# Reordering the Vector engine's activation-quantisation and SwiGLU product instructions within each pipelined step

A Trainium2 kernel in raw Bass, reviewed for correctness before it was run.

## The reference

~~~python
import numpy as np
import jax
import jax.numpy as jnp
def _softmax(x, axis=-1):
    return jax.nn.softmax(x, axis=axis)
def _gelu(x):
    return jax.nn.gelu(x, approximate=True)
def _silu(x):
    return jax.nn.silu(x)
def _sigmoid(x):
    return jax.nn.sigmoid(x)
def _layernorm(x, axis=-1, eps=1e-05):
    m = jnp.mean(x, axis=axis, keepdims=True)
    v = jnp.var(x, axis=axis, keepdims=True)
    return (x - m) / jnp.sqrt(v + eps)
def _scatter_add(tgt, idx, src, axis=0):
    return tgt.at[idx].add(src)
def _segment_sum(src, seg, n):
    return jax.ops.segment_sum(src, seg, n)
kernel_name = 'mk_prb_d1_jaxref_r4_01b6f6'
def setup_inputs(seed: int=0):
    np.random.seed(seed)
    _w = jnp.asarray
    def _L0_attn_setup():
        import jax, jax.numpy as jnp
        import numpy as np
        import math
        HIDDEN = 256
        HEADS = 8
        HEAD = HIDDEN // HEADS
        B, S = (2, 512)
        SCALE_BASE = 128
        EPS = 1e-05
        def _xpos(x, downscale=False):
            d = x.shape[-1]
            s = x.shape[-2]
            half = d // 2
            scale_vec = (jnp.arange(0, d, 2, dtype=jnp.float32) + 0.4 * d) / (1.4 * d)
            pos = jnp.arange(s, dtype=jnp.float32)
            scale = scale_vec[None, :] ** (pos[:, None] / SCALE_BASE)
            inv_freq = 1.0 / 10000.0 ** (jnp.arange(half, dtype=jnp.float32) / half)
            ang = pos[:, None] * inv_freq[None, :]
            sin, cos = (jnp.sin(ang), jnp.cos(ang))
            if downscale:
                scale = 1.0 / scale
            sinp = jnp.repeat(sin * scale, 2, axis=-1)
            cosp = jnp.repeat(cos * scale, 2, axis=-1)
            x1, x2 = (x[..., ::2], x[..., 1::2])
            rot = jnp.stack([-x2, x1], axis=-1).reshape(x.shape)
            return x * cosp + rot * sinp
        def _gammas(h):
            return 1.0 - jnp.exp(jnp.linspace(math.log(1.0 / 32), math.log(1.0 / 128), h)).astype(jnp.float32)
        key = jax.random.key(seed)
        ks = jax.random.split(key, 6)
        X = jax.random.normal(ks[0], (B, S, HIDDEN), dtype=jnp.float32)
        W_Q = jax.random.normal(ks[1], (HEADS, HIDDEN, HEAD), dtype=jnp.float32) / HIDDEN
        W_K = jax.random.normal(ks[2], (HEADS, HIDDEN, HEAD), dtype=jnp.float32) / HIDDEN
        W_V = jax.random.normal(ks[3], (HEADS, HIDDEN, HEAD), dtype=jnp.float32) / HIDDEN
        W_G = jax.random.normal(ks[4], (HIDDEN, HIDDEN), dtype=jnp.float32) / HIDDEN
        W_O = jax.random.normal(ks[5], (HIDDEN, HIDDEN), dtype=jnp.float32) / HIDDEN
        gn_weight = jnp.ones((HIDDEN,), dtype=jnp.float32)
        gn_bias = jnp.zeros((HIDDEN,), dtype=jnp.float32)
        return dict(X=X, W_Q=W_Q, W_K=W_K, W_V=W_V, W_G=W_G, W_O=W_O, gn_weight=gn_weight, gn_bias=gn_bias)
    _L0_attn_in = _L0_attn_setup()
    def _L0_ffn_setup():
        import jax, jax.numpy as jnp
        import numpy as np
        BLOCK = 16
        _GRID = jnp.array([0.0, 0.5, 1.0, 1.5, 2.0, 3.0, 4.0, 6.0], dtype=jnp.float32)
        _MID = jnp.array([0.25, 0.75, 1.25, 1.75, 2.5, 3.5, 5.0], dtype=jnp.float32)
        def fp4_quant_dequant(x):
            shape = x.shape
            xb = x.reshape(shape[:-1] + (shape[-1] // BLOCK, BLOCK))
            scale = jnp.max(jnp.abs(xb), axis=-1, keepdims=True) / 6.0
            scale = jnp.maximum(scale, jnp.float32(1e-12))
            xn = xb / scale
            idx = jnp.searchsorted(_MID, jnp.abs(xn))
            q = _GRID[idx] * jnp.sign(xn) * scale
            return q.reshape(shape)
        def fp4_linear(x, w):
            xq = fp4_quant_dequant(x)
            wq = fp4_quant_dequant(w)
            return jnp.einsum('bsk,nk->bsn', xq, wq)
        key = jax.random.key(seed)
        k1, k2, k3, k4 = jax.random.split(key, 4)
        H, I = (256, 704)
        x = jax.random.normal(k1, (4, 1024, H), dtype=jnp.float32)
        w_gate = jax.random.normal(k2, (I, H), dtype=jnp.float32) * 0.02
        w_up = jax.random.normal(k3, (I, H), dtype=jnp.float32) * 0.02
        w_down = jax.random.normal(k4, (H, I), dtype=jnp.float32) * 0.02
        return {'x': x, 'w_gate': w_gate, 'w_up': w_up, 'w_down': w_down}
    _L0_ffn_in = _L0_ffn_setup()
    _d = {'L0_attn_X': _L0_attn_in['X'], 'L0_attn_W_Q': _L0_attn_in['W_Q'], 'L0_attn_W_K': _L0_attn_in['W_K'], 'L0_attn_W_V': _L0_attn_in['W_V'], 'L0_attn_W_G': _L0_attn_in['W_G'], 'L0_attn_W_O': _L0_attn_in['W_O'], 'L0_attn_gn_weight': _L0_attn_in['gn_weight'], 'L0_attn_gn_bias': _L0_attn_in['gn_bias'], 'L0_ffn_w_gate': _L0_ffn_in['w_gate'], 'L0_ffn_w_up': _L0_ffn_in['w_up'], 'L0_ffn_w_down': _L0_ffn_in['w_down']}
    _x0 = _d['L0_attn_X']
    _d['L0_attn_X'] = jax.random.normal(jax.random.fold_in(jax.random.key(seed), 1), (8, 1024, 256), dtype=_x0.dtype)
    del _x0
    return _d
def reference(L0_attn_X, L0_attn_W_Q, L0_attn_W_K, L0_attn_W_V, L0_attn_W_G, L0_attn_W_O, L0_attn_gn_weight, L0_attn_gn_bias, L0_ffn_w_gate, L0_ffn_w_up, L0_ffn_w_down):
    def _L0_attn_ref(X, W_Q, W_K, W_V, W_G, W_O, gn_weight, gn_bias):
        import jax, jax.numpy as jnp
        import numpy as np
        import math
        HIDDEN = 256
        HEADS = 8
        HEAD = HIDDEN // HEADS
        B, S = (2, 512)
        SCALE_BASE = 128
        EPS = 1e-05
        def _xpos(x, downscale=False):
            d = x.shape[-1]
            s = x.shape[-2]
            half = d // 2
            scale_vec = (jnp.arange(0, d, 2, dtype=jnp.float32) + 0.4 * d) / (1.4 * d)
            pos = jnp.arange(s, dtype=jnp.float32)
            scale = scale_vec[None, :] ** (pos[:, None] / SCALE_BASE)
            inv_freq = 1.0 / 10000.0 ** (jnp.arange(half, dtype=jnp.float32) / half)
            ang = pos[:, None] * inv_freq[None, :]
            sin, cos = (jnp.sin(ang), jnp.cos(ang))
            if downscale:
                scale = 1.0 / scale
            sinp = jnp.repeat(sin * scale, 2, axis=-1)
            cosp = jnp.repeat(cos * scale, 2, axis=-1)
            x1, x2 = (x[..., ::2], x[..., 1::2])
            rot = jnp.stack([-x2, x1], axis=-1).reshape(x.shape)
            return x * cosp + rot * sinp
        def _gammas(h):
            return 1.0 - jnp.exp(jnp.linspace(math.log(1.0 / 32), math.log(1.0 / 128), h)).astype(jnp.float32)
        b, s, _ = X.shape
        h, _, dv = W_V.shape
        Q = _xpos(jnp.einsum('bse,hed->bhsd', X, W_Q))
        K = _xpos(jnp.einsum('bse,hed->bhsd', X, W_K), downscale=True)
        V = jnp.einsum('bse,hed->bhsd', X, W_V)
        gam = _gammas(h)
        n = jnp.arange(s)
        diff = n[:, None] - n[None, :]
        mask = diff >= 0
        D = jnp.where(mask[None], gam[:, None, None] ** jnp.where(mask, diff, 0)[None].astype(jnp.float32), 0.0)
        scores = jnp.einsum('bhsd,bhtd->bhst', Q, K) * D[None]
        Y = jnp.einsum('bhst,bhtv->bhsv', scores, V)
        Y = jnp.transpose(Y, (0, 2, 1, 3))
        mu = Y.mean(-1, keepdims=True)
        var = Y.var(-1, keepdims=True)
        Yn = ((Y - mu) / jnp.sqrt(var + EPS)).reshape(b, s, h * dv) * gn_weight + gn_bias
        gate = X @ W_G
        gate = gate * jax.nn.sigmoid(gate)
        return gate * Yn @ W_O
    def _L0_ffn_ref(x, w_gate, w_up, w_down):
        import jax, jax.numpy as jnp
        import numpy as np
        BLOCK = 16
        _GRID = jnp.array([0.0, 0.5, 1.0, 1.5, 2.0, 3.0, 4.0, 6.0], dtype=jnp.float32)
        _MID = jnp.array([0.25, 0.75, 1.25, 1.75, 2.5, 3.5, 5.0], dtype=jnp.float32)
        def fp4_quant_dequant(x):
            shape = x.shape
            xb = x.reshape(shape[:-1] + (shape[-1] // BLOCK, BLOCK))
            scale = jnp.max(jnp.abs(xb), axis=-1, keepdims=True) / 6.0
            scale = jnp.maximum(scale, jnp.float32(1e-12))
            xn = xb / scale
            idx = jnp.searchsorted(_MID, jnp.abs(xn))
            q = _GRID[idx] * jnp.sign(xn) * scale
            return q.reshape(shape)
        def fp4_linear(x, w):
            xq = fp4_quant_dequant(x)
            wq = fp4_quant_dequant(w)
            return jnp.einsum('bsk,nk->bsn', xq, wq)
        gate = fp4_linear(x, w_gate)
        y = fp4_linear(x, w_up)
        h = jax.nn.silu(gate) * y
        return fp4_linear(h, w_down)
    x = L0_attn_X
    xn = _layernorm(x, axis=-1)
    x = x + _L0_attn_ref(xn, L0_attn_W_Q, L0_attn_W_K, L0_attn_W_V, L0_attn_W_G, L0_attn_W_O, L0_attn_gn_weight, L0_attn_gn_bias) + _L0_ffn_ref(xn, L0_ffn_w_gate, L0_ffn_w_up, L0_ffn_w_down)
    return x
_drawn_inputs = setup_inputs
def setup_inputs(seed=0):
    import zlib
    import numpy as np
    out = dict(_drawn_inputs(seed))
    spreads = {'L0_attn_gn_weight': (1.0, 0.6), 'L0_attn_gn_bias': (0.0, 0.8)}
    factors = {'L0_attn_W_Q': 8.0,
     'L0_attn_W_K': 8.0,
     'L0_attn_W_V': 8.0,
     'L0_attn_W_G': 8.0,
     'L0_attn_W_O': 8.0}
    for name, (base, spread) in spreads.items():
        noise = np.random.default_rng([zlib.crc32(name.encode()), seed]).standard_normal(out[name].shape)
        drawn = base * np.exp(spread * noise) if base else spread * noise
        out[name] = jnp.asarray(drawn.astype(out[name].dtype))
    for name, factor in factors.items():
        out[name] = (out[name] * factor).astype(out[name].dtype)
    return out
~~~

## The kernel before

This version passed the check below.

Parts that the change does not touch are left out, as marked.

~~~python
import math
from contextlib import ExitStack
import numpy as np
import concourse.bass as bass
from concourse import mybir
F32 = mybir.dt.float32
F16 = mybir.dt.float16
BF16 = mybir.dt.bfloat16
F32R = mybir.dt.float32r
ALU = mybir.AluOpType
ACT = mybir.ActivationFunctionType
AX_X = mybir.AxisListType.X
P = 128
B, S, D = 8, 1024, 256
H, HD = 8, 32
G = 2
HG = H // G
F = 704
FH = F // 2
CHUNKS = S // P
TILES = B * CHUNKS
KD = D // P
KF = -(-F // P)
FL = F - (KF - 1) * P
NW = 2 * F // P
BLOCK = 16
SLOTS = 8
EPS = 1e-5
SCALE_BASE = 128
GROW = 2.0**22 * 16 / 15
LEAST = 2.0**22 * (1 + 2.0**-7)
DOWN = 1 - 2.0**-23
def tables():
# ... lines 34 to 46 left out
    causal = np.tile((np.arange(P)[None, :] >= np.arange(P)[:, None])[:, None, :], (1, G, 1))
    return dict(cos=by_chunk(cos), sin=by_chunk(sin), causal=causal.reshape(P, G * P), ident=np.eye(P))
def block_kernel(nc, x, w_q, w_k, w_v, w_g, w_o, gn_w, gn_b, w_gate, w_up, w_down, cos_d, sin_d,
# ... lines 50 to 52 left out
    with ExitStack() as ctx:
        def sb(name, shape, dt=F32):
            return ctx.enter_context(nc.sbuf_tensor(name, shape, dt))
        def sem(name):
            return ctx.enter_context(nc.semaphore(name))
# ... lines 58 to 83 left out
        NBW = (NW * D + KD * F) // BLOCK
# ... lines 85 to 91 left out
        x_shift = sb("x_shift", [P, 1])
        xn = sb("xn", [P, 2, D])
        x_max = sb("x_max", [P, D // BLOCK])
        x_scale = sb("x_scale", [P, D // BLOCK])
        x_inv = sb("x_inv", [P, D // BLOCK])
# ... lines 97 to 117 left out
        zT = sb("zT", [P, KD, P])
        silu = sb("silu", [P, 2, FH])
        h = sb("h", [P, F])
        h_max = sb("h_max", [P, F // BLOCK])
# ... lines 122 to 131 left out
        bank0 = ctx.enter_context(nc.psum_tensor("bank0", [P, 512], F32))
        bank1 = ctx.enter_context(nc.psum_tensor("bank1", [P, 512], F32))
        quad = ctx.enter_context(nc.psum_tensor("quad", [P, HG, 512], F32))
        bank6 = ctx.enter_context(nc.psum_tensor("bank6", [P, 512], F32))
        bank7 = ctx.enter_context(nc.psum_tensor("bank7", [P, 512], F32))
# ... lines 137 to 139 left out
        b_gate = [bank[2], bank[4]]
        b_up = [bank[3], bank[5]]
        b_hT = [bank[2], bank[3]]
        b_out = bank[4]
# ... lines 144 to 166 left out
        x_shifted = stage("x_shifted")
        x_scaled = stage("x_scaled", 4)
        x_round = stage("x_round", 3)
        xT_low = stage("xT_low")
        rope = stage("rope", 2)
# ... lines 172 to 174 left out
        z_mul = stage("z_mul")
        h_mul = stage("h_mul", 2)
        h_scaled = stage("h_scaled", 4)
        h_round = stage("h_round", 3)
# ... lines 179 to 183 left out
        h_divided = stage("h_divided")
        x_normed = stage("x_normed")
        x_abs = stage("x_abs")
        xT_high = stage("xT_high")
# ... lines 188 to 193 left out
        affine = stage("affine", KD)
        silus = stage("silus", 2)
        h_abs = stage("h_abs")
        hT_high = stage("hT_high", 2)
# ... lines 198 to 212 left out
        def step_upto(name, i):
            return upto(name, i + 2)
        def exists(n):
            return 0 <= n < TILES
        def blocks(ap):
            return ap.rearrange("p (b k) -> p b k", k=BLOCK)
        def heads(ap):
# ... lines 220 to 241 left out
        def _(sp):
# ... lines 243 to 251 left out
            def step(i):
                if exists(i - 1):
                    sp.wait_ge(summed, upto("summed", i - 1))
                    if i >= 2:
# ... lines 256 to 258 left out
                    load(i + AHEAD)
            tile, rest = divmod(F, P)
            load(0)
            sp.dma_start(raw_gu[:, 0:4, :], tiles_of(w_gate, 0, 4 * P)).then_inc(w_landed[0], 16)
            sp.dma_start(raw_gu[:, 4:tile, :], tiles_of(w_gate, 4 * P, tile * P)).then_inc(w_landed[1], 16)
            sp.dma_start(raw_gu[0:rest, tile, :], w_gate[tile * P:F, :]).then_inc(w_landed[1], 16)
            sp.dma_start(raw_gu[rest:P, tile, :], w_up[0:P - rest, :]).then_inc(w_landed[1], 16)
            sp.dma_start(raw_gu[:, tile + 1:8, :], tiles_of(w_up, P - rest, 8 * P - F)).then_inc(w_landed[1], 16)
            load(1)
            sp.dma_start(raw_gu[:, 8:NW, :], tiles_of(w_up, 8 * P - F, F)).then_inc(w_landed[2], 16)
            load(2)
            for r in range(KD):
                sp.dma_start(raw[:, NW * D + r * F:NW * D + (r + 1) * F],
                             w_down[r * P:(r + 1) * P, :]).then_inc(w_landed[GU_PARTS + r], 16)
            for n in range(3, AHEAD):
                load(n)
            for i in range(TILES + 1):
                step(i)
            sp.wait_ge(stored, upto("stored", TILES - 1))
        @block.gpsimd
        def _(pool):
            pool.memset(power[:], -0.5).then_inc(cleared, 1)
            pool.memset(moments[:], 1.0).then_inc(cleared, 1)
            pool.memset(state[:], 0.0).then_inc(cleared, 1)
            pool.wait_ge(cleared, 3)
            def step(i):
                pool.wait_ge(var_ready, step_upto("var_ready", i))
                if exists(i + 1):
                    pool.wait_ge(x_normed, upto("x_normed", i + 1))
                pool.tensor_tensor(rstd[:], var_eps[:], power[:], ALU.pow).then_inc(rstd_ready, 1)
                if exists(i):
                    pool.wait_ge(rope, upto("rope", i))
                    pool.tensor_tensor(qk[:], qk_cos[:], qk_sin[:], ALU.add).then_inc(rope_add, 1)
                    pool.wait_ge(h_scaled, upto("h_scaled", i))
                    pool.tensor_tensor(blocks(h_quot[:]), blocks(h[:]), spread(h_inv[:]),
                                       ALU.mult).then_inc(h_divided, 1)
                if exists(i + 2):
                    pool.wait_ge(x_scaled, upto("x_scaled", i + 2))
                    pool.tensor_tensor(blocks(x_quot[:]), blocks(xn[:, i % 2, :]), spread(x_inv[:]),
                                       ALU.mult).then_inc(x_divided, 1)
            def divide(n):
                cols, scales = PARTS[n], slice(PARTS[n].start // BLOCK, PARTS[n].stop // BLOCK)
                pool.wait_ge(w_scaled[n], 4)
                pool.tensor_tensor(blocks(raw[:, cols]), blocks(raw[:, cols]), spread(w_inv[:, scales]),
                                   ALU.mult).then_inc(w_divided, 1)
            def round_off(n):
                cols, at = PARTS[n], slice(PARTS[n].start // BLOCK, PARTS[n].stop // BLOCK)
                pool.wait_ge(w_abs, n + 1)
                pool.tensor_scalar(w_magic[:, cols], w_magic[:, cols], LEAST, None, ALU.max).then_inc(w_rounded[n], 1)
                pool.wait_ge(w_rounded[n], 1)
                pool.tensor_tensor(raw[:, cols], raw[:, cols], w_magic[:, cols], ALU.add).then_inc(w_rounded[n], 1)
                pool.wait_ge(w_rounded[n], 2)
                pool.tensor_tensor(w_grid[:, cols], raw[:, cols], w_magic[:, cols],
                                   ALU.subtract).then_inc(w_rounded[n], 1)
                pool.wait_ge(w_rounded[n], 3)
                pool.tensor_tensor(blocks(raw[:, cols]), blocks(w_grid[:, cols]), spread(w_scale[:, at]),
                                   ALU.mult).then_inc(w_rounded[n], 1)
            step(-2)
            divide(0)
            step(-1)
            divide(1)
            divide(2)
            pool.wait_ge(qkvg_high, 1)
            pool.tensor_tensor(w_qkvg_lo[:], w_qkvg[:], w_qkvg_hi[:].bitcast(F32), ALU.subtract).then_inc(qkvg_low, 1)
            divide(3)
            divide(4)
            round_off(3)
            for i in range(TILES + 1):
                step(i)
        @block.vector
        def _(dve):
            def bounds(n):
                return PARTS[n], slice(PARTS[n].start // BLOCK, PARTS[n].stop // BLOCK)
            def scale(*parts):
                for n in parts:
                    cols, at = bounds(n)
                    dve.wait_ge(w_landed[n], 16 * PART_LOADS[n])
                    dve.tensor_reduce(w_inv[:, at], blocks(raw[:, cols]), AX_X, ALU.max,
                                      apply_absolute_value=True).then_inc(w_scaled[n], 1)
                for n in parts:
                    cols, at = bounds(n)
                    dve.wait_ge(w_scaled[n], 1)
                    dve.tensor_scalar(w_scale[:, at], w_inv[:, at], 1.0 / 6.0, 1e-12,
                                      ALU.mult, ALU.max).then_inc(w_scaled[n], 1)
                for n in parts:
                    cols, at = bounds(n)
                    dve.wait_ge(w_scaled[n], 2)
                    dve.reciprocal(w_inv[:, at], w_scale[:, at]).then_inc(w_scaled[n], 1)
                for n in parts:
                    cols, at = bounds(n)
                    dve.wait_ge(w_scaled[n], 3)
                    dve.tensor_scalar(w_inv[:, at], w_inv[:, at], DOWN, None, ALU.mult).then_inc(w_scaled[n], 1)
            def round_off(*parts):
                for n in parts:
                    cols, at = bounds(n)
                    dve.wait_ge(w_abs, n + 1)
                    dve.scalar_tensor_tensor(raw[:, cols], w_magic[:, cols], LEAST, raw[:, cols],
                                             ALU.max, ALU.subtract).then_inc(w_rounded[n], 2)
                for n in parts:
                    cols, at = bounds(n)
                    dve.wait_ge(w_rounded[n], 2)
                    dve.scalar_tensor_tensor(w_grid[:, cols], w_magic[:, cols], LEAST, raw[:, cols],
                                             ALU.max, ALU.subtract).then_inc(w_rounded[n], 1)
                for n in parts:
                    cols, at = bounds(n)
                    dve.wait_ge(w_rounded[n], 3)
                    dve.tensor_tensor(blocks(raw[:, cols]), blocks(w_grid[:, cols]), spread(w_scale[:, at]),
                                      ALU.mult).then_inc(w_rounded[n], 1)
            def low_parts(n):
                for k, (hi, lo, src) in enumerate(weight_groups(n)):
                    dve.wait_ge(w_high, sum(PART_GROUPS[:n]) + k + 1)
                    dve.tensor_tensor(lo, src, hi.bitcast(F32), ALU.subtract).then_inc(w_low, 1)
            def centre_values():
                dve.wait_ge(c_landed, 16 * CONSTS)
                w_val = lambda k: heads(w_qkvg[:, k, 2 * D:3 * D])
                for k in range(KD):
                    dve.tensor_reduce(v_total[:, k * H:(k + 1) * H], w_val(k), AX_X, ALU.add).then_inc(v_centred, 1)
                for k in range(KD):
                    dve.wait_ge(v_centred, k + 1)
                    dve.scalar_tensor_tensor(w_val(k), spread(v_total[:, k * H:(k + 1) * H], HD), -1.0 / HD, w_val(k),
                                             ALU.mult, ALU.add).then_inc(v_centred, 1)
            def step(i):
                here, last, ahead = exists(i), exists(i - 1), exists(i + 2)
                u = i % CHUNKS
                if ahead:
                    dve.wait_ge(x_stats, upto("x_stats", i + 2, 1))
                    if i == -2:
                        dve.wait_ge(cleared, 3)
                    dve.bn_aggr(moments[:, 0:2], stats[:]).then_inc(x_stats, 1)
                if last:
                    dve.wait_ge(squared, upto("squared", i - 1))
                    dve.tensor_reduce(moments[:, 2:], heads(y_sq[:]), AX_X, ALU.add).then_inc(y_sum, 1)
                if i >= -2:
                    if ahead:
                        dve.wait_ge(x_stats, upto("x_stats", i + 2))
                    if last:
                        dve.wait_ge(y_sum, upto("y_sum", i - 1))
                    dve.tensor_scalar(var_eps[:], moments[:, 1:], EPS, None, ALU.add).then_inc(var_ready, 1)
                if last:
                    dve.wait_ge(h_round, upto("h_round", i - 1, 2))
                    if i >= 2:
                        dve.wait_ge(h_turned, upto("h_turned", i - 2))
                    dve.tensor_tensor(blocks(hq[:]), blocks(h_grid[:]), spread(h_scale[:]),
                                      ALU.mult).then_inc(h_round, 1)
                if here:
                    dve.wait_ge(qk_ready, upto("qk_ready", i))
                    if i == 0:
                        dve.wait_ge(tables_landed, 16 * 2)
                    if i >= 1:
                        dve.wait_ge(rope_add, upto("rope_add", i - 1))
                    dve.tensor_tensor(pairs(qk_cos[:]), pairs(b_qk), spread(cos[:, u, :], 2), ALU.mult).then_inc(rope, 1)
                    dve.tensor_tensor(pairs(qk_sin[:]), pairs(b_qk)[:, :, ::-1], pairs(sin[:, u, :]),
                                      ALU.mult).then_inc(rope, 1)
                if exists(i + 3):
                    dve.wait_ge(loaded, upto("loaded", i + 3))
                    dve.bn_stats(stats[:], x_in[:, (i + 3) % SLOTS, :]).then_inc(x_stats, 1)
                if ahead:
                    dve.wait_ge(rstd_ready, step_upto("rstd_ready", i))
                    dve.scalar_tensor_tensor(x_shift[:], moments[:, 0:1], -1.0, rstd[:, 0:1],
                                             ALU.mult, ALU.mult).then_inc(x_shifted, 1)
                if here:
                    dve.wait_ge(silus, upto("silus", i, 1))
                    if i >= 1:
                        dve.wait_ge(h_divided, upto("h_divided", i - 1))
                    dve.tensor_tensor(h[:, 0:FH], silu[:, 0, :], b_up[0][:, 0:FH], ALU.mult).then_inc(h_mul, 1)
                if last:
                    dve.wait_ge(rstd_ready, step_upto("rstd_ready", i))
                    if i >= 2:
                        dve.wait_ge(z_turned, upto("z_turned", i - 2))
                    dve.tensor_tensor(heads(y_hat[:]), heads(b_y[:, 0:D]), spread(rstd[:, 1:], HD),
                                      ALU.mult).then_inc(y_normed, 1)
                if exists(i + 1):
                    dve.wait_ge(x_abs, upto("x_abs", i + 1))
                    dve.scalar_tensor_tensor(x_diff[:], x_magic[:], LEAST, x_quot[:],
                                             ALU.max, ALU.subtract).then_inc(x_round, 1)
                    dve.wait_ge(x_round, upto("x_round", i + 1, 1))
                    dve.scalar_tensor_tensor(x_grid[:], x_magic[:], LEAST, x_diff[:],
                                             ALU.max, ALU.subtract).then_inc(x_round, 1)
                    dve.wait_ge(x_round, upto("x_round", i + 1, 2))
                    if i >= 0:
                        dve.wait_ge(x_turned, upto("x_turned", i))
                    dve.tensor_tensor(blocks(xq[:]), blocks(x_grid[:]), spread(x_scale[:]),
                                      ALU.mult).then_inc(x_round, 1)
                if ahead:
                    dve.wait_ge(x_normed, upto("x_normed", i + 2))
                    dve.tensor_reduce(x_max[:], blocks(xn[:, i % 2, :]), AX_X, ALU.max,
                                      apply_absolute_value=True).then_inc(x_scaled, 1)
                if here:
                    dve.wait_ge(silus, upto("silus", i, 2))
                    dve.tensor_tensor(h[:, FH:F], silu[:, 1, :], b_up[1][:, 0:FH], ALU.mult).then_inc(h_mul, 1)
                if here:
                    dve.wait_ge(h_mul, upto("h_mul", i))
                    dve.tensor_reduce(h_max[:], blocks(h[:]), AX_X, ALU.max,
                                      apply_absolute_value=True).then_inc(h_scaled, 1)
                if ahead:
                    dve.wait_ge(x_scaled, upto("x_scaled", i + 2, 1))
                    dve.tensor_scalar(x_scale[:], x_max[:], 1.0 / 6.0, 1e-12, ALU.mult, ALU.max).then_inc(x_scaled, 1)
                if here:
                    dve.wait_ge(s_ready, upto("s_ready", i))
                    if i == 0:
                        dve.wait_ge(c_landed, 16 * CONSTS)
                    if i >= 1:
                        dve.wait_ge(yT_ready, upto("yT_ready", i - 1))
                    mask = causal[:].unsqueeze(1).broadcast_to([P, 2, G * P])
                    dve.tensor_tensor(probs[:, 0:2, :], quad[:, 0:2, 0:G * P], mask, ALU.mult).then_inc(masked, 1)
                    dve.wait_ge(h_scaled, upto("h_scaled", i, 1))
                    dve.tensor_scalar(h_scale[:], h_max[:], 1.0 / 6.0, 1e-12, ALU.mult, ALU.max).then_inc(h_scaled, 1)
                    dve.tensor_tensor(probs[:, 2:4, :], quad[:, 2:4, 0:G * P], mask, ALU.mult).then_inc(masked, 1)
                    dve.wait_ge(h_scaled, upto("h_scaled", i, 2))
                    dve.reciprocal(h_max[:], h_scale[:]).then_inc(h_scaled, 1)
                if ahead:
                    dve.wait_ge(x_scaled, upto("x_scaled", i + 2, 2))
                    dve.reciprocal(x_max[:], x_scale[:]).then_inc(x_scaled, 1)
                if here:
                    dve.wait_ge(h_scaled, upto("h_scaled", i, 3))
                    dve.tensor_scalar(h_inv[:], h_max[:], DOWN, None, ALU.mult).then_inc(h_scaled, 1)
                if ahead:
                    dve.wait_ge(x_scaled, upto("x_scaled", i + 2, 3))
                    dve.tensor_scalar(x_inv[:], x_max[:], DOWN, None, ALU.mult).then_inc(x_scaled, 1)
                if exists(i + 1):
                    dve.wait_ge(xT_high, upto("xT_high", i + 1))
                    dve.tensor_tensor(xT_lo[:], tiles(b_xT), xT_hi[:].bitcast(F32), ALU.subtract).then_inc(xT_low, 1)
                if last:
                    for part in range(2):
                        ks = slice(part * (KF // 2), (part + 1) * (KF // 2))
                        dve.wait_ge(hT_high, upto("hT_high", i - 1, part + 1))
                        dve.tensor_tensor(hT_lo[:, ks, :], tiles(b_hT[part][:, 0:KF // 2 * P]),
                                          hT_hi[:, ks, :].bitcast(F32), ALU.subtract).then_inc(hT_low, 1)
                if here and u < CHUNKS - 1:
                    dve.wait_ge(kv_ready, state_upto("kv_ready", i))
                    if i >= 1:
                        dve.wait_ge(state_copy, state_upto("state_copy", i - 1))
                    if u == 0:
                        dve.tensor_copy(state_sum[:], b_kv[:, 0:G * HD]).then_inc(kv_add, 1)
                    else:
                        dve.tensor_tensor(state_sum[:], state_sum[:], b_kv[:, 0:G * HD], ALU.add).then_inc(kv_add, 1)
                if last:
                    dve.wait_ge(affine, upto("affine", i - 1))
                    if i >= 2:
                        dve.wait_ge(out_ready, upto("out_ready", i - 2))
                    dve.tensor_tensor(zT[:], u_T[:], tiles(b_zT[:, D:2 * D]), ALU.mult).then_inc(z_mul, 1)
                if here:
                    dve.wait_ge(h_abs, upto("h_abs", i))
                    dve.scalar_tensor_tensor(h_diff[:], h_magic[:], LEAST, h_quot[:],
                                             ALU.max, ALU.subtract).then_inc(h_round, 1)
                    dve.wait_ge(h_round, upto("h_round", i, 1))
                    dve.scalar_tensor_tensor(h_grid[:], h_magic[:], LEAST, h_diff[:],
                                             ALU.max, ALU.subtract).then_inc(h_round, 1)
                if last:
                    dve.wait_ge(out_ready, upto("out_ready", i - 1))
                    if i >= 3:
                        dve.wait_ge(stored, upto("stored", i - 3))
                    dve.tensor_tensor(y_out[:, (i - 1) % 2, :], b_out[:, 0:D], x_in[:, (i - 1) % SLOTS, :],
                                      ALU.add).then_inc(summed, 1)
            scale(0)
            step(-3)
            step(-2)
            scale(1)
            step(-1)
            scale(2, 3)
            round_off(0)
            scale(4)
            centre_values()
            round_off(1)
            low_parts(0)
            round_off(2, 4)
            for n in range(1, len(PARTS)):
                low_parts(n)
            for i in range(TILES + 1):
                step(i)
        @block.scalar
        def _(act):
            def step(i):
                here, last, ahead = exists(i), exists(i - 1), exists(i + 2)
                if last:
                    act.wait_ge(y_ready, upto("y_ready", i - 1))
                    if i >= 2:
                        act.wait_ge(y_sum, upto("y_sum", i - 2))
                    act.activation(y_sq[:], b_y[:, 0:D], ACT.Square, scale=HD ** -0.5).then_inc(squared, 1)
                if here:
                    act.wait_ge(gu_ready, upto("gu_ready", i, 1))
                    if i >= 1:
                        act.wait_ge(h_mul, upto("h_mul", i - 1, 1))
                    act.activation(silu[:, 0, :], b_gate[0][:, 0:FH], ACT.Silu).then_inc(silus, 1)
                if ahead:
                    act.wait_ge(x_shifted, upto("x_shifted", i + 2))
                    if i >= 0:
                        act.wait_ge(x_turned, upto("x_turned", i))
                    act.activation(xn[:, i % 2, :], x_in[:, (i + 2) % SLOTS, :], ACT.Identity,
                                   bias=x_shift[:], scale=rstd[:, 0:1]).then_inc(x_normed, 1)
                if here:
                    act.wait_ge(gu_ready, upto("gu_ready", i, 2))
                    if i >= 1:
                        act.wait_ge(h_mul, upto("h_mul", i - 1, 2))
                    act.activation(silu[:, 1, :], b_gate[1][:, 0:FH], ACT.Silu).then_inc(silus, 1)
                    act.wait_ge(qk_turned, upto("qk_turned", i))
                    if i >= 1:
                        act.wait_ge(yT_ready, upto("yT_ready", i - 1))
                    act.activation(kT[:], tiles(b_qkT[:, D:2 * D]), ACT.Copy).then_inc(qk_copy, 1)
                    act.activation(qT[:], tiles(b_qkT[:, 0:D]), ACT.Copy).then_inc(qk_copy, 1)
                    act.wait_ge(vg_ready, upto("vg_ready", i))
                    act.activation(val[:], b_vg[:, 0:D], ACT.Copy).then_inc(v_copy, 1)
                    if i >= 2:
                        act.wait_ge(z_turned, upto("z_turned", i - 2))
                    act.activation(gate[:, i % 2, :], b_vg[:, D:2 * D], ACT.Silu).then_inc(gate_silu, 1)
                if exists(i + 1):
                    act.wait_ge(x_turned, upto("x_turned", i + 1))
                    if i >= 0:
                        act.wait_ge(vg_ready, upto("vg_ready", i))
                    act.activation(xT_hi[:], tiles(b_xT), ACT.Copy).then_inc(xT_high, 1)
                if last:
                    if i >= 2:
                        act.wait_ge(out_ready, upto("out_ready", i - 2))
                    for part in range(2):
                        ks = slice(part * (KF // 2), (part + 1) * (KF // 2))
                        act.wait_ge(h_turned, upto("h_turned", i - 1, part + 1))
                        act.activation(hT_hi[:, ks, :], tiles(b_hT[part][:, 0:KF // 2 * P]),
                                       ACT.Copy).then_inc(hT_high, 1)
                if last:
                    act.wait_ge(z_turned, upto("z_turned", i - 1))
                    if i >= 2:
                        act.wait_ge(z_mul, upto("z_mul", i - 2))
                    for k in range(KD):
                        act.activation(u_T[:, k, :], b_zT[:, k * P:(k + 1) * P], ACT.Identity,
                                       bias=gnb[:, k:k + 1], scale=gnw[:, k:k + 1]).then_inc(affine, 1)
                if here:
                    act.wait_ge(yT_ready, upto("yT_ready", i))
                    if i >= 1:
                        act.wait_ge(y_ready, upto("y_ready", i - 1))
                    act.activation(yT[:], b_yT[:, 0:D], ACT.Copy).then_inc(yT_copy, 1)
                if here:
                    act.wait_ge(h_divided, upto("h_divided", i))
                    if i >= 1:
                        act.wait_ge(h_round, upto("h_round", i - 1, 2))
                    act.activation(h_magic[:], h_quot[:], ACT.Abs, scale=GROW).then_inc(h_abs, 1)
                if ahead:
                    act.wait_ge(x_divided, upto("x_divided", i + 2))
                    if i >= -1:
                        act.wait_ge(x_round, upto("x_round", i + 1, 2))
                    act.activation(x_magic[:], x_quot[:], ACT.Abs, scale=GROW).then_inc(x_abs, 1)
                if here and i % CHUNKS < CHUNKS - 1:
                    act.wait_ge(kv_add, state_upto("kv_add", i))
                    if i == 0:
                        act.wait_ge(cleared, 3)
                    for r in range(HG):
                        rows = slice(r * HD, (r + 1) * HD)
                        act.activation(tiles(state[:])[rows, :, rows], heads(state_sum[:])[rows],
                                       ACT.Copy).then_inc(state_copy, 1)
            def magnitude(n):
                act.wait_ge(w_divided, n + 1)
                act.activation(w_magic[:, PARTS[n]], raw[:, PARTS[n]], ACT.Abs, scale=GROW).then_inc(w_abs, 1)
            def high_parts(n):
                for k, (hi, lo, src) in enumerate(weight_groups(n)):
                    act.wait_ge(w_turned, sum(PART_GROUPS[:n]) + k + 1)
                    act.activation(hi, src, ACT.Copy).then_inc(w_high, 1)
            act.dma_start(ident[:], ident_d).then_inc(ident_landed, 16)
            for c, src in enumerate((w_q, w_k, w_v)):
                for k in range(KD):
                    act.dma_start(heads(w_qkvg[:, k, c * D:(c + 1) * D]),
                                  src[:, k * P:(k + 1) * P, :].rearrange("h p d -> p h d")).then_inc(c_landed, 16)
            step(-2)
            for dst, src in (
                (w_qkvg[:, :, 3 * D:4 * D], w_g.rearrange("(k p) d -> p k d", p=P)),
                (causal[:], causal_d),
                (w_out[:], w_o.rearrange("(k p) d -> p k d", p=P)),
                *((dst[:, k:k + 1], src[k * P:(k + 1) * P].rearrange("(p a) -> p a", a=1))
                  for dst, src in ((gnw, gn_w), (gnb, gn_b)) for k in range(KD)),
            ):
                act.dma_start(dst, src).then_inc(c_landed, 16)
            act.dma_start(cos[:], cos_d).then_inc(tables_landed, 16)
            act.dma_start(sin[:], sin_d).then_inc(tables_landed, 16)
            step(-1)
# ... lines 631 to 643 left out
        def _(pe):
# ... lines 645 to 648 left out
            def step(i):
                here, last = exists(i), exists(i - 1)
                u = i % CHUNKS
                lows = [slice(0, P)] * (KF - 1) + [slice(P - FL, P)]
                if here:
                    pe.wait_ge(xT_high, upto("xT_high", i))
                    pe.wait_ge(xT_low, upto("xT_low", i))
# ... lines 656 to 661 left out
                    for half in range(2):
                        if i == 0 and half == 1:
                            pe.wait_ge(w_low, sum(PART_GROUPS[:-1]))
                        if half == 1 and i >= 2:
                            pe.wait_ge(summed, upto("summed", i - 2))
                        for dst, c in ((b_gate[half], half * FH), (b_up[half], F + half * FH)):
                            for k in range(KD):
                                ins = product(dst[:, 0:FH], xT_hi[:, KD:], xT_lo[:, KD:], w_gu_hi[:, :, c:c + FH],
                                              w_gu_lo[:, :, c:c + FH], k, start=k == 0, stop=k == KD - 1)
                        ins.then_inc(gu_ready, 1)
                    if i == 0:
# ... lines 673 to 680 left out
                    ins.then_inc(vg_ready, 1)
                if here:
                    pe.wait_ge(qk_copy, upto("qk_copy", i))
                    pe.wait_ge(h_mul, upto("h_mul", i))
                    for g in range(G):
                        for r in range(HG):
                            rows = slice(r * HD, (r + 1) * HD)
                            ins = pe.matmul(quad[:, r, g * P:(g + 1) * P], kT[rows, g, :], qT[rows, g, :],
                                            start=True, stop=True)
                    ins.then_inc(s_ready, 1)
                if exists(i + 1):
                    pe.wait_ge(x_round, upto("x_round", i + 1))
                    for j in range(2 * KD):
                        src = xn[:, (i + 1) % 2, :] if j < KD else xq[:]
                        ins = pe.transpose(b_xT[:, j * P:(j + 1) * P], src[:, (j % KD) * P:(j % KD + 1) * P], ident[:])
                    ins.then_inc(x_turned, 1)
                if here and u < CHUNKS - 1:
                    pe.wait_ge(v_copy, upto("v_copy", i))
                    for g in range(G):
                        for r in range(HG):
                            rows, head = slice(r * HD, (r + 1) * HD), (g * HG + r) * HD
                            ins = pe.matmul(b_kv[rows, g * HD:(g + 1) * HD], qk[:, D + head:D + head + HD],
                                            val[:, head:head + HD], start=True, stop=True)
                    ins.then_inc(kv_ready, 1)
                if last:
                    pe.wait_ge(h_round, upto("h_round", i - 1))
                    if here:
                        pe.wait_ge(masked, upto("masked", i, 1))
                    for part in range(2):
# ... lines 710 to 713 left out
                    pe.wait_ge(y_normed, upto("y_normed", i - 1))
                    if here:
                        pe.wait_ge(masked, upto("masked", i))
                    for j in range(2 * KD):
                        src = y_hat[:] if j < KD else gate[:, (i - 1) % 2, :]
                        ins = pe.transpose(b_zT[:, j * P:(j + 1) * P], src[:, (j % KD) * P:(j % KD + 1) * P], ident[:])
                    ins.then_inc(z_turned, 1)
                if here:
                    pe.wait_ge(masked, upto("masked", i))
                    pe.wait_ge(v_copy, upto("v_copy", i))
# ... lines 724 to 726 left out
                    for g in range(G):
                        cols = slice(g * P, (g + 1) * P)
                        if u > 0:
                            pe.matmul(b_yT[:, cols], state[:, cols], qT[:, g, :], start=True, stop=False)
                        for r in range(HG):
                            rows, head = slice(r * HD, (r + 1) * HD), (g * HG + r) * HD
                            ins = pe.matmul(b_yT[rows, cols], val[:, head:head + HD],
                                            probs[:, r, cols], start=u == 0, stop=True)
                    ins.then_inc(yT_ready, 1)
                if last:
# ... lines 737 to 748 left out
                    ins.then_inc(out_ready, 1)
                if here:
                    pe.wait_ge(yT_copy, upto("yT_copy", i))
                    for g in range(G):
# ... lines 753 to 781 left out
AHEAD = 5
CONSTS = 3 * KD + 3 + 2 * KD
GU_PARTS = -(-NW // 4)
PARTS = ([slice(4 * n * D, min(4 * (n + 1), NW) * D) for n in range(GU_PARTS)]
         + [slice(NW * D + r * F, NW * D + (r + 1) * F) for r in range(KD)])
PART_LOADS = [1, 4, 1, 1, 1]
PART_GROUPS = [2] * len(PARTS)
_INS = ["L0_attn_X", "L0_attn_W_Q", "L0_attn_W_K", "L0_attn_W_V", "L0_attn_W_G", "L0_attn_W_O",
        "L0_attn_gn_weight", "L0_attn_gn_bias", "L0_ffn_w_gate", "L0_ffn_w_up", "L0_ffn_w_down"]
def kernel(**inputs):
# ... lines 792 to 801 left out
    for name, a in arrays.items():
        args.append(nc.dram_tensor(name, a.shape, _mybir.dt.from_np(a.dtype), kind="ExternalInput").ap())
    args.append(nc.dram_tensor("out_0_dram", (B, S, D), _mybir.dt.float32, kind="ExternalOutput").ap())
# ... lines 805 to 808 left out
~~~

## The change

Each Vector step holds a dependent chain that rounds tile i+1 to the fp4 grid: `x_diff`, then `x_grid`, then `xq`, each waiting for the one before. The change puts independent work into the gaps: the block maximum of tile i+2 goes between the first two, and the second half of `h` goes between the last two. The completion latency of each link is then covered by useful work. Because `x_max` now precedes `xq`, the later overwrite of `x_scale` gets its own wait on `x_round`.

~~~diff
--- before.py
+++ after.py
@@ -430,29 +430,33 @@
                 if exists(i + 1):
                     dve.wait_ge(x_abs, upto("x_abs", i + 1))
                     dve.scalar_tensor_tensor(x_diff[:], x_magic[:], LEAST, x_quot[:],
                                              ALU.max, ALU.subtract).then_inc(x_round, 1)
+                if ahead:
+                    dve.wait_ge(x_normed, upto("x_normed", i + 2))
+                    dve.tensor_reduce(x_max[:], blocks(xn[:, i % 2, :]), AX_X, ALU.max,
+                                      apply_absolute_value=True).then_inc(x_scaled, 1)
+                if exists(i + 1):
                     dve.wait_ge(x_round, upto("x_round", i + 1, 1))
                     dve.scalar_tensor_tensor(x_grid[:], x_magic[:], LEAST, x_diff[:],
                                              ALU.max, ALU.subtract).then_inc(x_round, 1)
+                if here:
+                    dve.wait_ge(silus, upto("silus", i, 2))
+                    dve.tensor_tensor(h[:, FH:F], silu[:, 1, :], b_up[1][:, 0:FH], ALU.mult).then_inc(h_mul, 1)
+                if exists(i + 1):
                     dve.wait_ge(x_round, upto("x_round", i + 1, 2))
                     if i >= 0:
                         dve.wait_ge(x_turned, upto("x_turned", i))
                     dve.tensor_tensor(blocks(xq[:]), blocks(x_grid[:]), spread(x_scale[:]),
                                       ALU.mult).then_inc(x_round, 1)
-                if ahead:
-                    dve.wait_ge(x_normed, upto("x_normed", i + 2))
-                    dve.tensor_reduce(x_max[:], blocks(xn[:, i % 2, :]), AX_X, ALU.max,
-                                      apply_absolute_value=True).then_inc(x_scaled, 1)
-                if here:
-                    dve.wait_ge(silus, upto("silus", i, 2))
-                    dve.tensor_tensor(h[:, FH:F], silu[:, 1, :], b_up[1][:, 0:FH], ALU.mult).then_inc(h_mul, 1)
                 if here:
                     dve.wait_ge(h_mul, upto("h_mul", i))
                     dve.tensor_reduce(h_max[:], blocks(h[:]), AX_X, ALU.max,
                                       apply_absolute_value=True).then_inc(h_scaled, 1)
                 if ahead:
                     dve.wait_ge(x_scaled, upto("x_scaled", i + 2, 1))
+                    if i >= -1:
+                        dve.wait_ge(x_round, upto("x_round", i + 1))
                     dve.tensor_scalar(x_scale[:], x_max[:], 1.0 / 6.0, 1e-12, ALU.mult, ALU.max).then_inc(x_scaled, 1)
                 if here:
                     dve.wait_ge(s_ready, upto("s_ready", i))
                     if i == 0:
~~~

## The check

The check is the build for the chip, then a run in the instruction-level simulator with its race detector on. The run must end, and the outputs must be finite and agree with the reference within bounds. The ways it can end:

A. it passes
B. a data race: two accesses to the same memory (SBUF, PSUM or DRAM) that nothing orders, a PSUM bank conflict among them
C. a semaphore race: a wait that different increments can meet, or an increment or clear that is not ordered with a wait and can change what the wait sees
D. deadlock or hang: instructions wait on each other for ever, whether the build finds the cycle, the simulator stops, or the run times out
E. NaN or inf turns up in an output or on the way
F. wrong values: finite, but they differ from the reference by more than the check allows
G. a read of memory that was never written or still holds another tile's data, or an access out of bounds
H. the build refuses the kernel: no space, an operand or instruction that the hardware rules do not allow, or a check of the builder such as low-precision accumulation
I. the chip stops the program with an error

## The review, before the run

Only the Vector stream changes. The new order in `step(i)` is `x_diff`(i+1), `x_max`(i+2), `x_grid`(i+1), second half of `h`(i), `xq`(i+1), `h_max`(i), `x_scale`(i+2). The order of increments within each semaphore (`x_round`, `x_scaled`, `h_mul`) is unchanged.

**`x_scale`, the riskiest buffer.** `xq` reads tile i+1's scale, and the later `tensor_scalar` overwrites it with tile i+2's. Before, the wait on `x_scaled` (i+2, 1) sufficed because `x_max` was issued after `xq`. Now `x_max` precedes `xq`, so that wait proves nothing about `xq`. The added `dve.wait_ge(x_round, upto("x_round", i + 1))` closes this. `x_round` has three increments a tile and `xq` gives the third, so the target is 3(i+2). At i = -1 that is 3, met by tile 0's `xq` in the same step. At i = -2 no `xq` exists and the guard skips the wait. `ahead` ends at i = TILES-3, where tile i+1 still exists.

**Deadlock.** `x_grid` and `xq` are now issued behind waits on `x_normed`(i+2) and `silus`(i, 2), so neither may need `x_round`(i+1) at 2 or 3.
- `x_normed`(i+2) needs `x_shifted`(i+2), issued earlier in this Vector step, and `x_turned`(i). The Tensor engine gives the latter in step i-1 after `x_round`(i).
- Ahead of it in Scalar's queue are the `y_sq` write of tile i-1, already awaited through `squared` earlier in this Vector step, `silu` half 0, already awaited by the first `h` product, and step i-1. The latter's `x_magic` write waits for `x_divided`(i+1) and `x_round`(i, 2), and neither needs `x_round`(i+1).
- `silus`(i, 2) needs `gu_ready`(i, 2) and `h_mul`(i-1, 2). The gate/up matmuls precede the transposes that wait for `x_round`(i+1), and their `summed`(i-2) wait is met in Vector step i-1.
- In step -1, `x_normed`(1) needs Pool's step -1, which sits behind `divide(0)`. That needs only `scale(0)`, finished before Vector's step -3.
- At i = 0 the gate/up weight waits are met before Vector's `step(0)`.

No cycle appears.

**`x_max`.** It is overwritten earlier, while step i-1's `x_inv` instruction read it. Pool waits for all four `x_scaled` increments of tile i+1 before step i's `rstd`. `rstd_ready` leads to `x_shifted` and then `x_normed`(i+2), which the reduce awaits. Ordered.

**`x_quot`, `x_magic`, `x_inv`.** Pool rewrites `x_quot` after `x_scaled`(i+2) reaches 4, now explicitly behind `x_round`(i+1) and so behind `x_diff`. Scalar rewrites `x_magic` after `x_round`(i+1, 2), which covers both readers. `x_inv` is rewritten after `x_abs`(i+1), which follows `x_divided`(i+1).

**`x_diff`, `x_grid`, `xq`.** The RAW waits at counts 1 and 2 moved with their instructions. `xq` keeps its wait on `x_turned`(i), so the transposes have finished reading the old tile.

**`xn`.** The reduce reads slot i % 2 after `x_normed`(i+2). Scalar writes that slot after `x_turned`(i), so losing the earlier Vector wait on `x_turned` costs nothing.

**`h` and PSUM.** The second product reads `bank[5]` after `silus`(i, 2). Scores overwrite `quad` only after `h_mul`(i). That count no longer implies `xq`(i+1), but the scores touch nothing of `xq`, and the transposes wait on `x_round` themselves. `h_max` still waits for both `h_mul` increments.

**Semaphores.** `x_round` and `x_scaled` are incremented by Vector alone in a fixed order, so the new wait has one possible meeting increment.

**Tail.** At TILES-2 `ahead` is false and the rounding chain runs with the `h` product between. At TILES-1 only `here` and `last` work remains, and at TILES only `last` work.

**Numerics and build.** Operands, shapes, dtypes and arithmetic are identical. No allocation is added.

The place that deserves the least trust is the `x_scale` overwrite, and the new wait covers it on every trip that needs it.

A 94%, B 2.5%, C 0.5%, D 1.5%, E 0.2%, F 0.7%, G 0.2%, H 0.3%, I 0.1%

Forecast: A.

## The result

The version passed the check. It also gave the right result on a Trainium2 chip.

## An earlier try

An earlier version of this change failed with a data race:

~~~text
RaceCondition: Single-core race (core 0)
WRITE(x_scale) without proper synchronization with prior op READ(x_scale) which is DVE instruction #25, but this WRITE is only synchronized with DVE instructions through #24.
Prior Instruction I-1095 : DVE TensorTensor wait:S[x_round]>=2 out=[dt.float32@xq_set:[[256, 128], [1, 256]]] in=[dt.float16@x_grid_set:[[256, 128], [1, 256]], dt.float32@x_scale_set:[[16, 128], [1, 16], [0, 16]]] op=AluOpType.mult  update:S[x_round]++1
Current Instruction I-1097 : DVE TensorScalarPtr wait:S[x_scaled]>=5 out=[dt.float32@x_scale_set:[[16, 128], [1, 16]]] in=[dt.float32@x_max_set:[[16, 128], [1, 16]], 0.16666666666666666, 0.000000000001] op0=AluOpType.mult reverse0=False op1=AluOpType.max reverse1=False apply_transpose=False is_tensor_scalar_addr=False is_scalar_tensor_tensor=False is_tensor_tensor_scan=False negate_second_output=False  update:S[x_scaled]++1
~~~

From that version to this one:

~~~diff
--- before.py
+++ after.py
@@ -448,18 +448,20 @@
                         dve.wait_ge(x_turned, upto("x_turned", i))
                     dve.tensor_tensor(blocks(xq[:]), blocks(x_grid[:]), spread(x_scale[:]),
                                       ALU.mult).then_inc(x_round, 1)
                 if here:
                     dve.wait_ge(h_mul, upto("h_mul", i))
                     dve.tensor_reduce(h_max[:], blocks(h[:]), AX_X, ALU.max,
                                       apply_absolute_value=True).then_inc(h_scaled, 1)
                 if ahead:
                     dve.wait_ge(x_scaled, upto("x_scaled", i + 2, 1))
+                    if i >= -1:
+                        dve.wait_ge(x_round, upto("x_round", i + 1))
                     dve.tensor_scalar(x_scale[:], x_max[:], 1.0 / 6.0, 1e-12, ALU.mult, ALU.max).then_inc(x_scaled, 1)
                 if here:
                     dve.wait_ge(s_ready, upto("s_ready", i))
                     if i == 0:
                         dve.wait_ge(c_landed, 16 * CONSTS)
                     if i >= 1:
                         dve.wait_ge(yT_ready, upto("yT_ready", i - 1))
                     mask = causal[:].unsqueeze(1).broadcast_to([P, 2, G * P])
                     dve.tensor_tensor(probs[:, 0:2, :], quad[:, 0:2, 0:G * P], mask, ALU.mult).then_inc(masked, 1)
~~~

## Which parts matter

Each of these was run through the same check:

- the change without its part at lines 434 to 434 (from `dve.wait_ge(x_round, upto("x_round", i + 1, 1))`) of the kernel before: deadlocked ("DeadlockException: Deadlock detected! / simulate(): machine quiescent with 28 timeline(s) still parked — deadlock: /   core 0 I-1065: parked on SemWait { wait: SyncWait { sync_type: semaphore, id: 133, ant_name: Some("x_scaled"), wait_mode: sem_ge_imm, wait_value: Some(1), wait_reg: None }, receive_overhead_ns: 7 }")
- the change without its part at lines 437 to 437 (from `dve.wait_ge(x_round, upto("x_round", i + 1, 2))`) of the kernel before: deadlocked ("DeadlockException: Deadlock detected! / simulate(): machine quiescent with 43 timeline(s) still parked — deadlock: /   core 0 I-1204: parked on SemWait { wait: SyncWait { sync_type: semaphore, id: 141, ant_name: Some("h_mul"), wait_mode: sem_ge_imm, wait_value: Some(2), wait_reg: None }, receive_overhead_ns: 7 }")
- the change without its part at lines 442 to 448 (from `if ahead:`) of the kernel before: failed with a data race ("RaceCondition: Single-core race (core 0) / WRITE(x_max) without proper synchronization with prior op WRITE(x_max) which is DVE instruction #10, but this WRITE is only synchronized with DVE instructions through #9. / Prior Instruction I-1065 : DVE TensorReduce wait:S[x_normed]>=1 out=[dt.float32@x_max_set:[[16, 128], [1, 16]]] in=[dt.float32@xn_set:[[512, 128], [16, 16], [1, 16]]] op=AluOpType.max axis=AxisListType.X apply_absolute_value=True  update:S[x_scaled]++1")

## Why

**`x_scale`, the place that decides.** In each Vector step from i = -1 to TILES-3 `xq` reads tile i+1's scale. Later in the step `dve.tensor_scalar(x_scale[:], x_max[:], ...)` writes tile i+2's scale into the same buffer. Both run on the Vector engine, and the check does not accept issue order alone as an ordering between them.

In the kernel before, the reduce into `x_max` came after `xq`. The wait `upto("x_scaled", i + 2, 1)`, met by that reduce, therefore covered `xq` as well. The change moves the reduce ahead of `x_grid`, so the same wait no longer reaches `xq`.

The version that passed adds `dve.wait_ge(x_round, upto("x_round", i + 1))`. `x_round` has three increments a tile, and `xq` gives the third, so the full count means that `xq` has finished.

The earlier try differs only by this guarded wait, and it raced. Its writer waits for `S[x_scaled]>=5`. With four increments a tile, 5 is the first increment of tile 1, so i = -1. Its reader waits for `S[x_round]>=2`, which is tile 0's `xq` in the same step. `here` is false at i = -1, so neither `h` product runs there. The moved reduce alone uncovered this race.

**The new wait cannot hang by itself.** `xq` precedes the wait in the same Vector stream. At i = -2 there is no `xq`, and `if i >= -1` skips the wait. A wait for the second of the tile's three increments would have reached `x_grid` but not `xq` (not run).

**No cycle through the other engines.** Vector now waits for `x_normed`(i+2) before `x_grid`, and for `silus`(i, 2) before `xq`. In Scalar's step, the `xn` write and the second `Silu` come before `act.wait_ge(x_turned, upto("x_turned", i + 1))`. That later wait is the first in Scalar's step that needs `x_round`(i+1), through the Tensor engine's transposes. Scalar therefore supplies both of Vector's new needs before it asks for `xq`. Had either stood behind that wait, Scalar would have waited for the transposes, they for `xq`, and `xq` for Scalar (not run). The passing run shows that no such cycle exists, including through the lines left out above.

**`x_max`.** Tile i+1's `x_inv` instruction must have read it before the moved reduce overwrites it. `x_diff` stands just before the reduce and waits for `x_abs`(i+1). That needs `x_divided`(i+1), which Pool gives only after all four `x_scaled` increments of tile i+1.

**Runs with a part left out.**
- Without the insertion at line 434 the early reduce is missing, while the old one is still deleted. The wait for `x_scaled` at 1 then has no instruction left ahead of it to meet it, and the run deadlocks there.
- Without the insertion at line 437 the second `h` product is gone. `h_mul` gets one increment a tile, and something parks at 2. Vector's `h_max` and Tensor's scores both wait for that count, and the message does not say which is I-1204. Scalar asks for it one step later, but is held before that at `x_turned`(1), which Tensor gives after the scores.
- Without the deletion at 442 to 448 both reduces remain, and both copies of the second `h` product. The named reduce waits for `S[x_normed]>=1`, which is tile 0, so i = -2. There `exists(i + 1)` is false, and the two reduces follow each other with no wait on the first. The check reports a write-write race on `x_max`.

**Not settled.** The first two runs remove an instruction altogether, so they do not test its new place against its old one. Moving only the reduce, or only the `h` product, was not run. No timing is shown, so whether the reorder gains speed is open.

## On a chip

A simulator pass alone leaves open how the silicon overlaps neighbouring Vector instructions; the Trainium skill's page "VectorE: DVE Perf Modes" reports stale same-engine reads after writes with no semaphore, and the code keeps a wait on each link of the rounding chain. This version was also run on a Trainium2 chip and gave the right result. Whether the earlier try's read-then-overwrite of `x_scale` would go wrong on a chip rests on nothing shown.

## The review in hindsight

The forecast was right, and the deciding step was the one on `x_scale`: "Now `x_max` precedes `xq`, so that wait proves nothing about `xq`. The added `dve.wait_ge(x_round, upto("x_round", i + 1))` closes this." The earlier try confirms it exactly, because without that wait the check reports the race the review describes. The review also named this overwrite as the place that deserves the least trust, and counted the target 3 at i = -1 and the skip at i = -2.

The deadlock section reached the right result, and it listed what stands ahead of the `xn` write in Scalar's queue. It did not say outright that Scalar's `xT_hi` wait on `x_turned`(i+1), which needs `xq`, stands after both the `xn` write and the second `Silu` of that step. That order, with the Tensor engine's gate/up matmuls before its transposes, is part of what keeps Vector's two new waits from closing a cycle.

The `x_max` argument is correct, though it goes round through `rstd_ready`. The wait on `x_abs`(i+1) at `x_diff`, one instruction ahead of the moved reduce, gives the same ordering more directly.

## What to carry to other kernels

When an instruction moves earlier in one engine's stream, list the later waits that its increment meets, and ask which other instructions those waits had covered only because they stood before it. Here the moved reduce silently stopped covering the read of `x_scale`, and one explicit wait on the reader's own semaphore restored the order. On the Vector engine this check reported two conflicting accesses that no wait ordered, for a read followed by an overwrite and for two writes alike. When an instruction is moved by inserting and deleting, confirm that it occurs exactly once: with it missing, the semaphore count fell short and both such runs here deadlocked; with it doubled, the reduce raced with its own copy.
